# A change to a kernel

A Trainium2 kernel in raw Bass. Each change is traced through the code before it is run; then its result is given, and at the end why.

## The inputs

From the reference program:

~~~python
kernel_name = 'mk_adaln_ffn_d1_seqx_r4_36aad2'
~~~

The reference program's inputs, by name, type and shape:

~~~text
x: float32 [32, 64, 512]
itok_B_1_198: int32 [32]
L0_cond_weights: float32 [200, 64, 64]
L0_ffn_gate_W_packed: int32 [4096, 256]
L0_ffn_gate_scales: float32 [4096, 16]
L0_ffn_up_W_packed: int32 [4096, 256]
L0_ffn_up_scales: float32 [4096, 16]
L0_ffn_down_W_packed: int32 [512, 2048]
L0_ffn_down_scales: float32 [512, 128]
~~~

## The kernel

This version passes the check below.

~~~python
from contextlib import ExitStack
import concourse.bass as bass
from concourse import mybir
F32 = mybir.dt.float32
F16 = mybir.dt.float16
I32 = mybir.dt.int32
U16 = mybir.dt.uint16
U32 = mybir.dt.uint32
ALU = mybir.AluOpType
ACT = mybir.ActivationFunctionType
AX = mybir.AxisListType
P = 128
G = 4
R = 32
N = 512
LO_UP = 2.0 ** 11
H_EXP = 14
W_EXP = 12
INTER_EXP = -13
LEAST = 2.0 ** -100
EXP_BITS = 0x7F800000
GELU_C = 0.7978845608028654
GELU_A = 0.044715
CODE_MASK = 0x8E00
CODE_EXP = 14
def build(nc, x, itok, cond_w, gate_q, gate_s, up_q, up_s, down_q, down_s, out):
    B, C, H = x.shape
    SAMPLES, _, D = cond_w.shape
    MLP = gate_q.shape[0]
    TOK = B * D
    TG = TOK // N
    TT = TOK // P
    TPG = N // P
    KC = H // P
    SC = MLP // (2 * P)
    BG = 2 * G * KC
    BLK = 3 * BG
    PIECES = 6
    PB = BLK // PIECES
    PW = PB * R
    RING = TT // TPG
    SCALES = MLP * H // R // P
    HP = R // 2
    assert C == 64 and D == 64 and BG == 2 * H // R and TG == 4 and SC % 2 == 0
    ctx = ExitStack()
    with ctx:
        def sb(name, shape, dt):
            return ctx.enter_context(nc.sbuf_tensor(name, shape, dt))
        def sem(name):
            return ctx.enter_context(nc.semaphore(name))
        acc = sb("acc", [P, TT, H], F32)
        h_hi = sb("h_hi", [P, KC, TOK], F16)
        h_lo = sb("h_lo", [P, KC, TOK], F16)
        w_hi = sb("w_hi", [P, 2 * BLK, R], F16)
        w_lo = sb("w_lo", [P, 2 * BLK, R], F16)
        w_down_small = sb("w_down_small", [P, 2 * BG, R], F16)
        inter_hi = sb("inter_hi", [P, 2, 2, N], F16)
        inter_lo = sb("inter_lo", [P, 2, 2, N], F16)
        packed = sb("packed", [P, 2 * BLK, HP], I32)
        scales = sb("scales", [P, 2 * BLK], F32)
        shifted = sb("shifted", [P, 2, PB * HP], I32)
        codes = sb("codes", [P, 2, PB * HP], U16)
        w_row = sb("w_row", [P, PW], F32)
        w_col = sb("w_col", [P, 3, PW], F32)
        scale_now = sb("scale_now", [P, PB], F32)
        poly = sb("poly", [P, 2, N], F32)
        tanh = sb("tanh", [P, 2, N], F32)
        inter = sb("inter", [P, 2, N], F32)
        x_col = sb("x_col", [P, RING, 2, H], F32)
        h_full = sb("h_full", [P, KC, TOK], F32)
        all_scales = sb("all_scales", [P, 3, SCALES + 1], F32)
        w_max = sb("w_max", [P, 3], F32)
        w_top = sb("w_top", [P, 3], F32)
        w_factor = sb("w_factor", [P, 3], F32)
        h_max = sb("h_max", [P, TT // 2 + 1], F32)
        h_most = sb("h_most", [P, 1], F32)
        behind = sb("behind", [P, P], I32)
        identity = sb("identity", [P, P], F32)
        ones = sb("ones", [3, P], F32)
        w_largest = sb("w_largest", [3, 1], F32)
        w_diagonal = sb("w_diagonal", [3, 3], F32)
        h_largest = sb("h_largest", [1, 1], F32)
        h_top = sb("h_top", [P, 1], F32)
        h_factor = sb("h_factor", [P, 1], F32)
        gate_unit = sb("gate_unit", [P, 1], F32)
        down_unit = sb("down_unit", [P, 1], F32)
        h_square = sb("h_square", [P, 1], F32)
        w_product = sb("w_product", [P, 1], F32)
        mix = sb("mix", [P, TT, D], F32)
        mix_pair = sb("mix_pair", [P, TT, P // C, D], F32)
        who = sb("who", [P, B], I32)
        held = sb("held", [P, B], I32)
        chan = sb("chan", [P, TT], I32)
        row = sb("row", [P, TT], U32)
        bank = ctx.enter_context(nc.psum_tensor("bank", [P, 8, N], F32))
        rows_ps, all_ps = bank[:, 7, 0:P], bank[:, 7, P:P + 3]
        gate_ps = [bank[:, 0, :], bank[:, 2, :]]
        up_ps = [bank[:, 1, :], bank[:, 3, :]]
        x_loaded = [sem(f"x_loaded{t}") for t in range(TT // 2)]
        who_loaded = sem("who_loaded")
        chan_made = sem("chan_made")
        who_held = sem("who_held")
        row_made = sem("row_made")
        scales_loaded = sem("scales_loaded")
        least_set = sem("least_set")
        w_max_done = sem("w_max_done")
        behind_made = sem("behind_made")
        identity_made = sem("identity_made")
        w_max_turned = sem("w_max_turned")
        w_largest_done = sem("w_largest_done")
        w_diagonal_done = sem("w_diagonal_done")
        w_top_done = sem("w_top_done")
        w_power_done = sem("w_power_done")
        w_factor_done = sem("w_factor_done")
        h_full_done = sem("h_full_done")
        h_max_done = sem("h_max_done")
        h_most_done = sem("h_most_done")
        h_most_turned = sem("h_most_turned")
        h_largest_done = sem("h_largest_done")
        h_top_done = sem("h_top_done")
        h_power_done = sem("h_power_done")
        h_factor_done = sem("h_factor_done")
        unit_done = sem("unit_done")
        units_ready = sem("units_ready")
        w_small_done = sem("w_small_done")
        mix_cleared = sem("mix_cleared")
        mix_placed = sem("mix_placed")
        mix_loaded = [sem(f"mix_loaded{t}") for t in range(TT // 2)]
        packed_loaded = [[sem(f"packed_loaded{p}{k}") for k in range(3)] for p in range(2)]
        x_turned = sem("x_turned")
        h_ready = sem("h_ready")
        h_hi_done = sem("h_hi_done")
        h_scaled_done = sem("h_scaled_done")
        h_lo_done = sem("h_lo_done")
        shift_done = sem("shift_done")
        codes_done = sem("codes_done")
        scale_done = sem("scale_done")
        w_row_done = sem("w_row_done")
        w_col_done = sem("w_col_done")
        w_hi_done = sem("w_hi_done")
        w_lo_done = sem("w_lo_done")
        gate_ready = sem("gate_ready")
        up_ready = sem("up_ready")
        square_done = sem("square_done")
        poly_done = sem("poly_done")
        arg_done = sem("arg_done")
        tanh_done = sem("tanh_done")
        gelu_done = sem("gelu_done")
        inter_done = sem("inter_done")
        inter_hi_done = sem("inter_hi_done")
        inter_lo_done = sem("inter_lo_done")
        down_ready = sem("down_ready")
        acc_done = sem("acc_done")
        stored = sem("stored")
        x_tok = x.rearrange("(t b) c h -> t (b c) h", b=P // C)
        out_tok = out.rearrange("(t b) c h -> t (b c) h", b=P // C)
        LOADS = 2 * G
        def steps(eng, step):
            step(0, 0, 0, first=True)
            step(0, 0, 1, second=True)
            with eng.Fori(0, 2) as j:
                step(0, 1, j)
            with eng.Fori(1, SC // 2 - 1) as s:
                with eng.Fori(0, 2) as j:
                    step(s, 0, j)
                with eng.Fori(0, 2) as j:
                    step(s, 1, j)
            with eng.Fori(0, 2) as j:
                step(SC // 2 - 1, 0, j)
            with eng.Fori(0, 2) as j:
                step(SC // 2 - 1, 1, j, last=True)
        def number(s, par, j, q):
            return s * (2 * TG) + j * 2 + (par * TG + q)
        GATE, UP, DOWN = range(3)
        def stored_piece(t, slot, kind, half):
            if kind == DOWN:
                return t.rearrange("p (s n h o m) w -> p s n h o (m w)", s=2, n=3, h=2, o=1)[:, slot, kind, half]
            return t.rearrange("p (s n g c k) w -> p s n c g (k w)", s=2, n=3, c=2, k=KC)[:, slot, kind, half]
        def weight_piece(t, slot, kind, half):
            if kind == DOWN:
                return t.rearrange("p (s n h a k) r -> p s n h a k r", s=2, n=3, h=2, k=KC)[:, slot, kind, half]
            return t.rearrange("p (s n c k g) r -> p s n c g k r", s=2, n=3, c=2, k=KC)[:, slot, kind, half]
        def in_blocks(t):
            return t.rearrange("p (a k r) -> p a k r", k=KC, r=R)
        def piece(s, par, j, kind):
            return s * (2 * PIECES) + j * 3 + (par * PIECES + kind), par % 2, kind, j
        FIRST = [(0, 0, GATE, 0), (1, 0, UP, 0), (2, 0, GATE, 1), (3, 0, UP, 1),
                 (4, 0, DOWN, 0), (5, 0, DOWN, 1)]
        block = ctx.enter_context(nc.Block())
        @block.sync
        def _(sp):
            sp.dma_start(who[:, :], itok.rearrange("(o b) -> o b", o=1).to_broadcast([P, B])
                         ).then_inc(who_loaded, 16)
            def load(sc, par, kind):
                words, scale = ((gate_q, gate_s), (up_q, up_s), (down_q, down_s))[kind]
                rows = bass.ds(sc * (2 * P), 2 * P)
                blocks = slice(par * BLK + kind * BG, par * BLK + (kind + 1) * BG)
                run = 2 if kind == DOWN else KC
                for g in range(G):
                    to = slice(g * R, (g + 1) * R)
                    if kind == DOWN:
                        w_from = words[:, bass.ds(sc * (2 * G * HP) + g * 2 * HP, 2 * HP)]
                        s_from = scale[:, bass.ds(sc * (2 * G) + g * 2, 2)]
                    else:
                        w_from = words[rows, g * KC * HP:(g + 1) * KC * HP]
                        s_from = scale[rows, g * KC:(g + 1) * KC]
                    sp.dma_start(packed[to, blocks, :].rearrange("r (b k) w -> r b (k w)", k=run),
                                 w_from.rearrange("(b r) w -> r b w", r=R)).then_inc(packed_loaded[par][kind], 16)
                    sp.dma_start(scales[to, blocks].rearrange("r (b k) -> r b k", k=run),
                                 s_from.rearrange("(b r) k -> r b k", r=R)).then_inc(packed_loaded[par][kind], 16)
            def load_x(pair):
                tiles = slice(pair * 2, pair * 2 + 2)
                sp.dma_start(acc[:, tiles, :], x_tok[tiles].rearrange("t p h -> p t h")
                             ).then_inc(x_loaded[pair], 16)
            load_x(0)
            load_x(1)
            load_x(2)
            load(0, 0, GATE)
            load_x(3)
            load(0, 0, UP)
            for pair in range(4, TT // 2):
                sp.wait_ge(x_turned, (pair - 2) * 2)
                load_x(pair)
            load(0, 0, DOWN)
            for kind in (GATE, UP, DOWN):
                load(1, 1, kind)
            with sp.Fori(1, SC // 2) as s:
                for par in range(2):
                    sp.wait_ge(w_row_done, s * (2 * PIECES) - (1 - par) * PIECES)
                    for kind in (GATE, UP, DOWN):
                        load(s * 2 + par, par, kind)
            for t in range(TT):
                sp.wait_ge(acc_done, (SC - 1) * TT + t + 1)
                sp.dma_start(out_tok[t], acc[:, t, :]).then_inc(stored, 16)
            sp.wait_ge(stored, 16 * TT)
        @block.gpsimd
        def _(pool):
            for b in range(P // C):
                nc.gpsimd.iota(chan[b * C:(b + 1) * C, :], [[0, TT]], base=0,
                               channel_multiplier=1).then_inc(chan_made, 1)
            pool.wait_ge(chan_made, P // C)
            nc.gpsimd.iota(behind[:, :], [[1, P]], base=0, channel_multiplier=-1).then_inc(behind_made, 1)
            pool.wait_ge(row_made, 2)
            def gather(t):
                pool.indirect_dma_start(
                    out=mix[:, t, :], out_offset=None,
                    in_=cond_w.rearrange("s c d -> (s c) d"),
                    in_offset=bass.IndirectOffsetOnAxis(ap=row[:, t:t + 1], axis=0)
                ).then_inc(mix_loaded[t // 2], 16)
            def weights_lo(n, slot, kind, half):
                pool.wait_ge(w_hi_done, n + 1)
                nc.gpsimd.tensor_tensor(weight_piece(w_lo, slot, kind, half), in_blocks(w_col[:, kind, :]),
                                        weight_piece(w_hi, slot, kind, half),
                                        ALU.subtract).then_inc(w_lo_done, 1)
            def hidden_lo(t, kc):
                pool.wait_ge(h_scaled_done, (t - 1) * KC + kc + 1)
                part = (slice(None), kc, slice(t * N, (t + 1) * N))
                nc.gpsimd.tensor_tensor(h_lo[part], h_full[part], h_hi[part],
                                        ALU.subtract).then_inc(h_lo_done, 1)
            for t in range(TT):
                gather(t)
            weights_lo(*FIRST[0])
            weights_lo(*FIRST[1])
            pool.wait_ge(h_lo_done, KC)
            hidden_lo(1, 0)
            weights_lo(*FIRST[2])
            hidden_lo(1, 1)
            hidden_lo(1, 2)
            weights_lo(*FIRST[3])
            weights_lo(*FIRST[4])
            hidden_lo(1, 3)
            hidden_lo(2, 0)
            weights_lo(*FIRST[5])
            for kc in (1, 2, 3):
                hidden_lo(2, kc)
            for kc in range(KC):
                hidden_lo(3, kc)
            def step(s, par, j, first=False, second=False, last=False):
                if not last:
                    for kind in (GATE, UP, DOWN):
                        weights_lo(*piece(s, par + 1, j, kind))
            steps(pool, step)
        @block.scalar
        def _(act):
            for kind, scale in enumerate((gate_s, up_s, down_s)):
                act.dma_start(all_scales[:, kind, 0:SCALES],
                              scale.rearrange("(p n) k -> p (n k)", p=P)).then_inc(scales_loaded, 16)
            def turn_x(pair):
                act.wait_ge(x_loaded[pair], 16)
                if pair >= RING:
                    act.wait_ge(h_ready, pair - RING + 1)
                for i in range(2):
                    nc.scalar.activation(
                        x_col[:, pair % RING, i, :].rearrange("p (k g r) -> p g k r", k=KC, r=R),
                        acc[:, pair * 2 + i, :].rearrange("p (g k r) -> p g k r", k=KC, r=R),
                        ACT.Copy).then_inc(x_turned, 1)
            def keep_h(pair):
                act.wait_ge(h_ready, pair + 1)
                nc.scalar.activation(
                    h_full[:, :, pair * 2 * P:(pair + 1) * 2 * P].rearrange("p k (i t) -> p i k t", i=2),
                    bank[:, pair % 4 * 2:pair % 4 * 2 + 2, :].rearrange("p i (k t) -> p i k t", k=KC),
                    ACT.Copy).then_inc(h_full_done, 1)
            def weights_hi(n, slot, kind, half):
                act.wait_ge(w_col_done, n + 1)
                hi = weight_piece(w_hi, slot, kind, half)
                nc.scalar.activation(hi, in_blocks(w_col[:, kind, :]), ACT.Copy).then_inc(w_hi_done, 1)
                if kind == DOWN:
                    act.wait_ge(w_hi_done, n + 1)
                    nc.scalar.activation(
                        w_down_small[:, :, :].rearrange("p (s h a k) r -> p s h a k r", s=2, h=2, k=KC)[:, slot, half],
                        hi, ACT.Copy, scale=1.0 / LO_UP).then_inc(w_small_done, 1)
            def hidden_hi(t, kc):
                part = (slice(None), kc, slice(t * N, (t + 1) * N))
                nc.scalar.activation(h_hi[part], h_full[part], ACT.Copy,
                                     scale=h_factor[:, :]).then_inc(h_hi_done, 1)
                if t:
                    act.wait_ge(h_hi_done, t * KC + kc + 1)
                    nc.scalar.activation(h_full[part], h_full[part], ACT.Copy,
                                         scale=h_factor[:, :]).then_inc(h_scaled_done, 1)
            for pair in range(RING):
                turn_x(pair)
            for pair in range(TT // 2):
                keep_h(pair)
                if pair + RING < TT // 2:
                    turn_x(pair + RING)
                if pair == 2:
                    weights_hi(*FIRST[0])
            weights_hi(*FIRST[1])
            act.wait_ge(h_factor_done, 1)
            act.wait_ge(h_full_done, TT // 2)
            for kc in range(KC):
                hidden_hi(0, kc)
            hidden_hi(1, 0)
            weights_hi(*FIRST[2])
            hidden_hi(1, 1)
            hidden_hi(1, 2)
            weights_hi(*FIRST[3])
            left = {(0, 0): ([(1, 3)], [(2, 0)]), (0, 1): ([(2, 1)], [(2, 2), (2, 3)]),
                    (1, 0): ([(3, 0)], [(3, 1)]), (1, 1): ([(3, 2)], [(3, 3)])}
            act.wait_ge(units_ready, 1)
            def step(s, par, j, first=False, second=False, last=False):
                for q in range(2):
                    u = number(s, par, j, q)
                    for c in range(2):
                        act.wait_ge(gate_ready, u * 2 + (c + 1))
                        nc.scalar.activation(poly[:, c, :], gate_ps[c], ACT.Square,
                                             scale=gate_unit[:, :]).then_inc(square_done, 1)
                        if first and q == 0:
                            weights_hi(*FIRST[4 + c])
                        elif first:
                            weights_hi(*piece(s, par + 1, j, UP if c else GATE))
                        elif c == 1 and not last:
                            weights_hi(*piece(s, par + 1, j, DOWN if q else GATE))
                        act.wait_ge(arg_done, u * 2 + (c + 1))
                        nc.scalar.activation(tanh[:, c, :], tanh[:, c, :], ACT.Tanh).then_inc(tanh_done, 1)
                        if first:
                            for chunk in left[q, c][0]:
                                hidden_hi(*chunk)
                        act.wait_ge(inter_done, u * 2 + (c + 1))
                        if not first:
                            act.wait_ge(down_ready, u * TPG - TPG)
                        nc.scalar.activation(inter_hi[:, q, c, :], inter[:, c, :], ACT.Copy,
                                             scale=1.0 / LO_UP).then_inc(inter_hi_done, 1)
                        if first:
                            for chunk in left[q, c][1]:
                                hidden_hi(*chunk)
                    if first and q:
                        weights_hi(*piece(s, par + 1, j, DOWN))
                    elif not (first or last) and q == 0:
                        weights_hi(*piece(s, par + 1, j, UP))
            steps(act, step)
        @block.vector
        def _(dve):
            nc.vector.memset(mix_pair[:, :, :, :], 0.0).then_inc(mix_cleared, 1)
            dve.wait_ge(who_loaded, 16)
            nc.vector.tensor_scalar(held[:, :], who[:, :], 0.0, float(SAMPLES - 1), ALU.max,
                                    ALU.min).then_inc(who_held, 1)
            dve.wait_ge(who_held, 1)
            dve.wait_ge(chan_made, P // C)
            for b in range(P // C):
                half = slice(b * C, (b + 1) * C)
                nc.vector.scalar_tensor_tensor(row[half, :], held[half, :].rearrange("p (t b) -> p b t", b=P // C)[:, b],
                                               float(C), chan[half, :], ALU.mult, ALU.add).then_inc(row_made, 1)
            nc.vector.memset(all_scales[:, :, SCALES:], LEAST).then_inc(least_set, 1)
            nc.vector.memset(h_max[:, TT // 2:], LEAST).then_inc(least_set, 1)
            nc.vector.memset(ones[:, :], 1.0).then_inc(identity_made, 1)
            dve.wait_ge(behind_made, 1)
            nc.vector.tensor_scalar(identity[:, :], behind[:, :], 0.0, None, ALU.is_equal).then_inc(identity_made, 1)
            def unpack(n, slot, kind, half, loads):
                dve.wait_ge(packed_loaded[slot][kind], loads * (16 * LOADS))
                runs = 1 if kind == DOWN else G
                for t in range(2):
                    nc.vector.tensor_scalar(shifted[:, t, :].rearrange("p (a w) -> p a w", a=runs),
                                            stored_piece(packed, slot, kind, half), 28 - 4 * t, 3,
                                            ALU.logical_shift_left,
                                            ALU.arith_shift_right).then_inc(shift_done, 1)
            def mask(n, slot, kind, half):
                dve.wait_ge(shift_done, n * 2 + 2)
                nc.vector.tensor_scalar(codes[:, :, :],
                                        shifted[:, :, :].bitcast(U16).rearrange("p t (w e) -> p t w e", e=2)[:, :, :, 1],
                                        CODE_MASK, None, ALU.bitwise_and).then_inc(codes_done, 1)
                runs = 1 if kind == DOWN else G
                nc.vector.tensor_scalar(scale_now[:, :].rearrange("p (a k) -> p a k", a=runs),
                                        stored_piece(scales[:, :].unsqueeze(2), slot, kind, half),
                                        w_factor[:, kind:kind + 1], None, ALU.mult).then_inc(scale_done, 1)
            def scale(n, slot, kind, half):
                dve.wait_ge(codes_done, n + 1)
                dve.wait_ge(scale_done, n + 1)
                nc.vector.tensor_tensor(
                    w_row[:, :].rearrange("p (b i t) -> p t b i", t=2, i=HP),
                    codes[:, :, :].bitcast(F16).rearrange("p t (b i) -> p t b i", i=HP),
                    scale_now[:, :].unsqueeze(1).unsqueeze(3).to_broadcast([P, 2, PB, HP]),
                    ALU.mult).then_inc(w_row_done, 1)
            def turn(n, slot, kind, half, before=3):
                dve.wait_ge(w_row_done, n + 1)
                if before:
                    dve.wait_ge(w_lo_done, n - (before - 1))
                nc.vector.transpose(w_col[:, kind, :], w_row[:, :]).then_inc(w_col_done, 1)
            def first_piece(p, before=0):
                unpack(*p, 1)
                mask(*p)
                scale(*p)
                turn(*p, before)
            def largest_h(pair):
                dve.wait_ge(h_full_done, pair + 1)
                nc.vector.tensor_reduce(h_max[:, pair:pair + 1], h_full[:, :, pair * 2 * P:(pair + 1) * 2 * P],
                                        AX.XY, ALU.max, apply_absolute_value=True).then_inc(h_max_done, 1)
            def power(top, n, done):
                nc.vector.tensor_scalar(top[:, :].bitcast(I32), all_ps[:, 0:n].bitcast(I32), EXP_BITS, None,
                                        ALU.bitwise_and).then_inc(done, 1)
                dve.wait_ge(done, 1)
            def inverse(out, top, exp, done):
                nc.vector.tensor_scalar(out[:, :].bitcast(I32), top[:, :].bitcast(I32), -1.0,
                                        float((254 + exp) << 23), ALU.mult, ALU.add).then_inc(done, 1)
            def hidden_lo():
                for kc in range(KC):
                    part = (slice(None), kc, slice(0, N))
                    dve.wait_ge(h_hi_done, kc + 1)
                    nc.vector.scalar_tensor_tensor(h_lo[part], h_full[part], h_factor[:, :], h_hi[part],
                                                   ALU.mult, ALU.subtract).then_inc(h_lo_done, 1)
            def place_mix(pair):
                dve.wait_ge(mix_loaded[pair], 16 * 2)
                for b in range(P // C):
                    part = (slice(b * C, (b + 1) * C), slice(pair * 2, pair * 2 + 2))
                    nc.vector.tensor_copy(mix_pair[part + (b,)], mix[part]).then_inc(mix_placed, 1)
            dve.wait_ge(mix_cleared, 1)
            dve.wait_ge(scales_loaded, 16 * 3)
            dve.wait_ge(least_set, 2)
            nc.vector.tensor_reduce(w_max[:, :], all_scales[:, :, :], AX.X, ALU.max,
                                    apply_absolute_value=True).then_inc(w_max_done, 1)
            dve.wait_ge(w_max_turned, 1)
            nc.vector.tensor_reduce(w_largest[:, :], rows_ps[0:3], AX.X, ALU.max).then_inc(w_largest_done, 1)
            dve.wait_ge(w_largest_done, 1)
            nc.vector.tensor_scalar(w_diagonal[:, :], identity[0:3, 0:3], w_largest[:, :], None,
                                    ALU.mult).then_inc(w_diagonal_done, 1)
            place_mix(0)
            dve.wait_ge(w_top_done, 1)
            power(w_top, 3, w_power_done)
            inverse(w_factor, w_top, W_EXP + CODE_EXP, w_factor_done)
            dve.wait_ge(w_factor_done, 1)
            unpack(*FIRST[0], 1)
            mask(*FIRST[0])
            scale(*FIRST[0])
            place_mix(1)
            turn(*FIRST[0], 0)
            place_mix(2)
            first_piece(FIRST[1])
            for pair in range(3, TT // 2):
                place_mix(pair)
                if pair == 6:
                    unpack(*FIRST[2], 1)
                    mask(*FIRST[2])
                largest_h(pair - 3)
            for pair in range(TT // 2 - 3, TT // 2):
                largest_h(pair)
            dve.wait_ge(h_max_done, TT // 2)
            nc.vector.tensor_reduce(h_most[:, :], h_max[:, :], AX.X, ALU.max).then_inc(h_most_done, 1)
            nc.vector.tensor_scalar(w_product[:, :], w_top[:, 0:1], w_top[:, 1:2], w_top[:, 2:3],
                                    ALU.mult, ALU.mult).then_inc(unit_done, 1)
            scale(*FIRST[2])
            dve.wait_ge(h_most_turned, 1)
            nc.vector.tensor_reduce(h_largest[:, :], rows_ps[0:1], AX.X, ALU.max).then_inc(h_largest_done, 1)
            turn(*FIRST[2], 2)
            dve.wait_ge(h_top_done, 1)
            power(h_top, 1, h_power_done)
            inverse(h_factor, h_top, H_EXP, h_factor_done)
            nc.vector.tensor_scalar(gate_unit[:, :], h_top[:, :], w_top[:, 0:1], 2.0 ** -(H_EXP + W_EXP),
                                    ALU.mult, ALU.mult).then_inc(unit_done, 1)
            nc.vector.tensor_scalar(h_square[:, :], h_top[:, :], h_top[:, :], 2.0 ** -(INTER_EXP + W_EXP),
                                    ALU.mult, ALU.mult).then_inc(unit_done, 1)
            dve.wait_ge(unit_done, 3)
            nc.vector.tensor_tensor(down_unit[:, :], h_square[:, :], w_product[:, :], ALU.mult).then_inc(units_ready, 1)
            unpack(*FIRST[3], 1)
            dve.wait_ge(h_factor_done, 1)
            dve.wait_ge(units_ready, 1)
            hidden_lo()
            mask(*FIRST[3])
            scale(*FIRST[3])
            turn(*FIRST[3], 2)
            first_piece(FIRST[4])
            def gelu(n, c):
                dve.wait_ge(square_done, n)
                nc.vector.tensor_scalar(poly[:, c, :], poly[:, c, :], GELU_C * GELU_A, GELU_C,
                                        ALU.mult, ALU.add).then_inc(poly_done, 1)
                dve.wait_ge(poly_done, n)
                nc.vector.scalar_tensor_tensor(tanh[:, c, :], gate_ps[c], gate_unit[:, :], poly[:, c, :],
                                               ALU.mult, ALU.mult).then_inc(arg_done, 1)
                dve.wait_ge(tanh_done, n)
                nc.vector.scalar_tensor_tensor(tanh[:, c, :], tanh[:, c, :], 1.0, gate_ps[c],
                                               ALU.add, ALU.mult).then_inc(gelu_done, 1)
                dve.wait_ge(gelu_done, n)
                dve.wait_ge(up_ready, n)
                nc.vector.scalar_tensor_tensor(
                    inter[:, c, :], tanh[:, c, :], 0.5 * LO_UP * 2.0 ** (INTER_EXP - 2 * (H_EXP + W_EXP)),
                    up_ps[c], ALU.mult, ALU.mult).then_inc(inter_done, 1)
            def split_lo(n, q, c):
                dve.wait_ge(inter_hi_done, n)
                nc.vector.scalar_tensor_tensor(inter_lo[:, q, c, :], inter_hi[:, q, c, :], -LO_UP, inter[:, c, :],
                                               ALU.mult, ALU.add).then_inc(inter_lo_done, 1)
            def add_down(done, group, half):
                for i in (2 * half, 2 * half + 1):
                    dve.wait_ge(down_ready, done + (i + 1))
                    tile = acc[:, bass.ds(group * TPG + i, 1), :].rearrange("p o h -> p (o h)")
                    nc.vector.scalar_tensor_tensor(tile, bank[:, 4 + i, :], down_unit[:, :], tile,
                                                   ALU.mult, ALU.add).then_inc(acc_done, 1)
            def step(s, par, j, first=False, second=False, last=False):
                for q in range(2):
                    u = number(s, par, j, q)
                    group = j * 2 if q else j * -2 + 3
                    p, p_up = piece(s, par + 1, j, DOWN if q else GATE), piece(s, par + 1, j, UP)
                    loads = s + ((par + 1) // 2 + 1)
                    if first:
                        gelu(u * 2 + 1, 0)
                        split_lo(u * 2 + 1, q, 0)
                        if q:
                            add_down(u * TPG - TPG, group, 0)
                            first_piece(piece(s, par + 1, j, UP), 3)
                        else:
                            first_piece(FIRST[5], 1)
                        gelu(u * 2 + 2, 1)
                        split_lo(u * 2 + 2, q, 1)
                        if q:
                            first_piece(piece(s, par + 1, j, DOWN), 3)
                            add_down(u * TPG - TPG, group, 1)
                        else:
                            first_piece(piece(s, par + 1, j, GATE), 3)
                        continue
                    if not last:
                        unpack(*p, loads)
                    gelu(u * 2 + 1, 0)
                    if not last:
                        mask(*p)
                    split_lo(u * 2 + 1, q, 0)
                    add_down(u * TPG - TPG, group, 0)
                    if not last:
                        scale(*p)
                        turn(*p)
                        if q == 0:
                            unpack(*p_up, loads)
                    gelu(u * 2 + 2, 1)
                    if not last and q == 0:
                        mask(*p_up)
                    split_lo(u * 2 + 2, q, 1)
                    if not last and q == 0:
                        scale(*p_up)
                        turn(*p_up)
                    add_down(u * TPG - TPG, group, 1)
            steps(dve, step)
            add_down((SC * TG - 1) * TPG, TG - 1, 0)
            add_down((SC * TG - 1) * TPG, TG - 1, 1)
        @block.tensor
        def _(pe):
            def for_all(maxima, n, made, turned, top, top_made, done):
                pe.wait_ge(made, 1)
                nc.tensor.matmul(rows_ps[0:n], maxima[:, :], identity[:, :], start=True, stop=True).then_inc(turned, 1)
                pe.wait_ge(top_made, 1)
                nc.tensor.matmul(all_ps[:, 0:n], ones[0:n, :], top[:, :], start=True, stop=True).then_inc(done, 1)
            pe.wait_ge(identity_made, 2)
            for_all(w_max, 3, w_max_done, w_max_turned, w_diagonal, w_diagonal_done, w_top_done)
            for pair in range(TT // 2):
                pe.wait_ge(mix_placed, (pair + 1) * (P // C))
                if pair == 3:
                    pe.wait_ge(w_power_done, 1)
                if pair >= 4:
                    pe.wait_ge(h_full_done, pair - 3)
                for i in range(2):
                    pe.wait_ge(x_turned, pair * 2 + i + 1)
                    for kc in range(KC):
                        last = nc.tensor.matmul(
                            bank[:, pair % 4 * 2 + i, kc * P:(kc + 1) * P],
                            x_col[:, pair % RING, i, kc * P:(kc + 1) * P],
                            mix_pair[:, pair * 2 + i, :, :].rearrange("p b d -> p (b d)"),
                            start=True, stop=True)
                last.then_inc(h_ready, 1)
            pe.wait_ge(h_full_done, TT // 2)
            for_all(h_most, 1, h_most_done, h_most_turned, h_largest, h_largest_done, h_top_done)
            def thrice(ps, terms, h_before=None):
                for n, (a_hi, a_lo, b_hi, b_lo, b_hi_for_lo) in enumerate(terms):
                    if h_before is not None:
                        pe.wait_ge(h_lo_done, h_before + n + 1)
                    nc.tensor.matmul(ps, a_hi, b_hi, start=(n == 0), stop=False)
                    nc.tensor.matmul(ps, a_hi, b_lo, start=False, stop=False)
                    last = nc.tensor.matmul(ps, a_lo, b_hi_for_lo, start=False, stop=(n == len(terms) - 1))
                return last
            def gate_up(par, group, c, h_before=None):
                tokens = bass.ds(group * N, N)
                for n, (ps, ready) in enumerate(((gate_ps[c], gate_ready), (up_ps[c], up_ready))):
                    w = [v[:, :, :].rearrange("p (s n c k g) r -> p s n c k (g r)", s=2, n=3, c=2,
                                              k=KC)[:, par, n, c] for v in (w_hi, w_lo)]
                    thrice(ps, [(w[0][:, kc], w[1][:, kc], h_hi[:, kc, tokens], h_lo[:, kc, tokens],
                                 h_hi[:, kc, tokens]) for kc in range(KC)],
                           h_before if n == 0 else None).then_inc(ready, 1)
            def down(slot, q, half, freed):
                w = [v[:, :, :].rearrange("p (s n b c) r -> p s n c b r", s=2, n=3, c=2)[:, slot, DOWN]
                     for v in (w_hi, w_lo)]
                small = w_down_small[:, :, :].rearrange("p (s b c) r -> p s c b r", s=2, c=2)[:, slot]
                for i in (2 * half, 2 * half + 1):
                    if freed is not None:
                        pe.wait_ge(acc_done, freed + (i + 1))
                    tile = slice(i * P, (i + 1) * P)
                    thrice(bank[:, 4 + i, :],
                           [(inter_hi[:, q, c, tile], inter_lo[:, q, c, tile], w[0][:, c], w[1][:, c], small[:, c])
                            for c in range(2)]).then_inc(down_ready, 1)
            def step(s, par, j, first=False, second=False, last=False):
                for q in range(2):
                    u = number(s, par, j, q)
                    slot = par if q else (j if par else j * -1 + 1)
                    freed = None if first else u * TPG - 2 * TPG
                    follows = not (first and q == 0)
                    pe.wait_ge(w_lo_done, s * (2 * PIECES) + (par * PIECES + 2))
                    if follows:
                        pe.wait_ge(inter_done, u * 2 - 1)
                    gate_up(par, j * 2 + q, 0, (j * 2 + q) * KC if first or second else None)
                    if follows:
                        pe.wait_ge(inter_lo_done, u * 2)
                        if q:
                            pe.wait_ge(w_lo_done, s * (2 * PIECES) + (par + 1) * PIECES)
                            pe.wait_ge(w_small_done, s * 4 + (par + 1) * 2)
                        down(slot, 1 - q, 0, freed)
                        pe.wait_ge(inter_done, u * 2)
                    pe.wait_ge(w_lo_done, s * (2 * PIECES) + (par * PIECES + (4 if first else 5)))
                    gate_up(par, j * 2 + q, 1)
                    if follows:
                        down(slot, 1 - q, 1, freed)
            steps(pe, step)
            pe.wait_ge(inter_lo_done, SC * TG * 2)
            down(1, 1, 0, (SC * TG - 2) * TPG)
            down(1, 1, 1, (SC * TG - 2) * TPG)
_INS = ['x', 'itok_B_1_198', 'L0_cond_weights', 'L0_ffn_gate_W_packed', 'L0_ffn_gate_scales',
        'L0_ffn_up_W_packed', 'L0_ffn_up_scales', 'L0_ffn_down_W_packed', 'L0_ffn_down_scales']
def kernel(**inputs):
    import numpy as np
    import concourse.bacc as bacc
    from concourse.bass_utils import run_bass_kernel_spmd as run
    nc = bacc.Bacc("TRN2", target_bir_lowering=False, num_devices=1)
    arrays, args = {}, []
    for name in _INS:
        a = np.ascontiguousarray(inputs[name])
        arrays[name] = a
        args.append(nc.dram_tensor(name, a.shape, mybir.dt.from_np(a.dtype), kind="ExternalInput").ap())
    out = nc.dram_tensor("out", arrays['x'].shape, F32, kind="ExternalOutput").ap()
    build(nc, *args, out)
    return run(nc, [arrays], core_ids=[0]).results[0]["out"]
~~~

## The check

Each version is built for the chip and then run in the instruction-level simulator with its race detector on. The run must end, and the outputs must be finite and agree with the reference within bounds. A version can fail by a data race, a semaphore race, a deadlock, NaN or inf, wrong values, a read of memory that it has not written, or a refusal by the build. The simulator fills memory that was never written with NaN and refuses most reads of bytes that still belong to an earlier tile. The race detector takes semaphore waits and drains, with what follows from them, as order. Queue order serves between TensorE's matmuls and transposes, except in the row-tile case below; on another engine it does not order a compute instruction's write after an earlier compute instruction's read, whatever the distance. It also counts as data races, when nothing orders them, two engines on one PSUM bank and 32-partition quadrant, reads included; two matmuls from different row tiles of one tiling mode into one bank and quadrant; and two Pool instructions in which different Q7 cores both read or both write the same 16 partitions, the cores being counted from each operand's start partition. A wait on an engine's compute instruction covers its earlier compute instructions. Most reads of SBUF or PSUM bytes last written under another tensor's name are refused, padding included.

## Change 1, to the kernel above

~~~diff
--- before.py
+++ after.py
@@ -570,12 +570,16 @@
             add_down((SC * TG - 1) * TPG, TG - 1, 1)
         @block.tensor
         def _(pe):
+            def warm(count):
+                for _ in range(count):
+                    nc.tensor.matmul(bank[:, 4, 0:P], identity[:, :], identity[:, :], start=True, stop=True)
             def for_all(maxima, n, made, turned, top, top_made, done):
                 pe.wait_ge(made, 1)
                 nc.tensor.matmul(rows_ps[0:n], maxima[:, :], identity[:, :], start=True, stop=True).then_inc(turned, 1)
                 pe.wait_ge(top_made, 1)
                 nc.tensor.matmul(all_ps[:, 0:n], ones[0:n, :], top[:, :], start=True, stop=True).then_inc(done, 1)
             pe.wait_ge(identity_made, 2)
+            warm(14)
             for_all(w_max, 3, w_max_done, w_max_turned, w_diagonal, w_diagonal_done, w_top_done)
             for pair in range(TT // 2):
                 pe.wait_ge(mix_placed, (pair + 1) * (P // C))
@@ -593,7 +597,9 @@
                             start=True, stop=True)
                 last.then_inc(h_ready, 1)
             pe.wait_ge(h_full_done, TT // 2)
+            warm(14)
             for_all(h_most, 1, h_most_done, h_most_turned, h_largest, h_largest_done, h_top_done)
+            warm(14)
             def thrice(ps, terms, h_before=None):
                 for n, (a_hi, a_lo, b_hi, b_lo, b_hi_for_lo) in enumerate(terms):
                     if h_before is not None:
~~~

### Trace

1. The diff, hunk by hunk.
 - Hunk 1a adds `warm(count)`: fp32 matmuls, stationary `identity`, moving `identity`, output `bank[:, 4, 0:P]`, `start=True, stop=True`, with no increment.
 - Hunk 1b calls `warm(14)` after `pe.wait_ge(identity_made, 2)`, before the weight-side `for_all`.
 - Hunk 2 calls `warm(14)` after `pe.wait_ge(h_full_done, TT // 2)`, and again after the `h_most` `for_all`.

2. Sizes. TG = 4 and N = 512 give TOK = 2048, TT = 16, so TT // 2 = 8 pairs. PSUM has 8 banks of 512 fp32. The warm output is 128 partitions by 128 fp32, bytes 0 to 511 of bank 4: one bank, inside the tensor. Both operands are [128, 128] fp32 in SBUF, K = M = N = 128. TensorE writes PSUM only, and this does. The dtype pair matches the existing `for_all` matmul. No tensor is allocated. The build finds nothing to refuse here.

3. Is `identity` written before the first warm matmul? DVE increments `identity_made` once for `memset(ones)` and once for `tensor_scalar(identity..., ALU.is_equal)`. Only these two sites exist, so 2 requires both completed. The tensor_scalar covers all 128 by 128 elements, after `behind_made`. Values are 0.0 and 1.0; the product is finite. `identity` is never written afterwards, so no later writer races with the 42 added reads.

4. Who touches bank 4? `gate_ps` is banks 0 and 2, `up_ps` banks 1 and 3, `rows_ps` and `all_ps` bank 7. The mixing loop writes `pair % 4 * 2 + i`: pairs 0/4 take banks 0,1; pairs 1/5 take 2,3; pairs 2/6 take 4,5; pairs 3/7 take 6,7. `keep_h` on ScalarE reads the same banks. `down` writes `4 + i`, and `add_down` on DVE reads `4 + i`. So bank 4 has PE writers, ScalarE at pairs 2 and 6, and DVE in `add_down`.

5. First warm against those. Nothing precedes it on bank 4. Could ScalarE read bank 4 while it runs? `keep_h(2)` waits `h_ready >= 3`, incremented by the last matmul of pair 2, which follows the warm matmuls on PE. The Trainium skill's TensorE page says matmuls start and complete in program order, so that wait covers the warm writes. Pair 2 then overwrites with `start=True` in all four 128-column parts.

6. Second warm. Last foreign use of bank 4 before it is `keep_h(6)`, which increments `h_full_done` to 7. PE waits for 8, reached by `keep_h(7)`, a later ScalarE instruction, so the bank 4 read is complete. `h_full` already holds the data; nothing later wants the mixing result from PSUM. In a middle trip, pair 4 waits `h_full_done >= 1`, and no warm matmul lies in the loop.

7. Third warm. DVE at this time reads `rows_ps` for `h_largest` and `all_ps` in `power(h_top...)`, both bank 7, while warm writes bank 4: different banks, no collision. ScalarE is past all its mixing reads; its next PSUM read is `gate_ps[0]` after `gate_ready >= 1`. Could DVE's `add_down` meet the warm writes? Its first call waits `down_ready >= 1` (u = 1, TPG = 4, done = 0, i = 0), incremented by `down`'s last matmul for i = 0, issued after warm. That closes it.

8. Does warm damage an accumulation? `start=True` clears the written bits over all of bank 4 in the touched quadrants. No group is open in bank 4 at any of the three calls: before the loop, after it, and before `thrice`. `thrice` begins `start=(n == 0)`, covering all 512 columns, so identity data in columns 0 to 127 is overwritten before being added to `acc`. At the first and last `down`, the same start applies.

9. Row tiles. The `ones[0:n]` matmul with K = 3 and K = 1 may use a smaller row tile, but its output is `all_ps` in bank 7. All bank 4 matmuls have K = 128: warm, mixing, and `down` with `inter_hi[:, q, c, tile]`. No two row tiles meet there.

10. Semaphores and progress. Warm increments nothing, so `w_max_turned`, `w_top_done`, `h_most_turned` and `h_top_done` keep one increment each and every threshold stands. Warm waits for nothing, so no cycle can form; it merely delays PE. A delay does not change ordering, which rests on the same waits. Python scoping is plain: `warm` is defined before use and captures `bank` and `identity`.

11. Forecast. The riskiest access is the second warm's write of bank 4 after ScalarE's read at pair 6; `pe.wait_ge(h_full_done, TT // 2)` closes it. The later DVE read is closed by `down_ready`. No fault was found, and a pass is expected.

Verdict before the run: it passes the check (chance of passing: 96 in 100).

### Result

The version passed the check.

## Why change 1 passed

A near version failed with a data race:

~~~text
PsumBankConflict: PSUM bank conflict (core 0): DVE READ(bank) and the earlier PE WRITE(bank) both use PSUM bank 7, partitions 0-31, and nothing orders them: the earlier instruction is PE instruction #105 and engine DVE is only synchronized with PE instructions through #96.
Prior Instruction I-3093 :  PE Matmult out=[dt.float32@bank_set+3584:[[4096, 128], [1, 128]]] in=[dt.float32@identity_set:[[128, 128], [1, 128]], dt.float32@identity_set:[[128, 128], [1, 128]]] start_tensor_calc=True stop_tensor_calc=True tile_size=(128, 128) tile_position=(0, 0) 
[cut]
~~~

From that version to this one:

~~~diff
--- before.py
+++ after.py
@@ -573,5 +573,5 @@
             def warm(count):
                 for _ in range(count):
-                    nc.tensor.matmul(rows_ps, identity[:, :], identity[:, :], start=True, stop=True)
+                    nc.tensor.matmul(bank[:, 4, 0:P], identity[:, :], identity[:, :], start=True, stop=True)
             def for_all(maxima, n, made, turned, top, top_made, done):
                 pe.wait_ge(made, 1)
~~~

The tightest place is the third `warm(14)`, issued right after the `h_most` `for_all`. When `h_top_done` is raised, DVE runs `power(h_top, 1, h_power_done)`, which reads `all_ps` in bank 7, while PE goes on into `warm` with no wait between. The line that keeps them apart is `nc.tensor.matmul(bank[:, 4, 0:P], ...)`: bank 4 is not bank 7.

The near version wrote `rows_ps`, and its message shows a PE write at element 3584 = 7 × 512, which is bank 7. Counting PE matmuls: 14 + 2 + 64 + 14 + 2 = 96, so #96 is the matmul that raises `h_top_done`, and #105 is the ninth of the third warm. The DVE read is likely the one in `power`; its instruction is cut from the message. The columns differ (`rows_ps` 0 to 127, `all_ps` from 128), but the Trainium skill's PSUM page, like the message, goes by bank and quadrant.

In bank 4, `pe.wait_ge(h_full_done, TT // 2)` covers the ScalarE reads before the second warm, later `h_ready` and `down_ready` increments cover the warm writes before other engines read, and `start=(n == 0)` discards the warm data.

On a chip. No chip run of this version is shown, and a pass in the simulator leaves that open.

The trace in hindsight. The forecast was right. Step 7 decided it: it set DVE's read of `all_ps` in bank 7 against the warm writes in bank 4, and the near version brings that read and those writes into one bank. Step 7 also counts the `rows_ps` read for `h_largest` as concurrent with the third warm, which is wrong: PE waits for `h_largest_done` before the second matmul of `for_all`, so that read is complete before the third warm starts. This slip does not change the result. Step 3 speaks of "the 42 added reads"; 42 is the number of added matmuls, each naming `identity` twice, so there are 84 operand reads. That changes nothing, as `identity` has no later writer. Step 11 calls the second warm the riskiest access; the near version shows the third as the one with no wait behind it. Apart from that slip, the bank, wait and `start` facts of steps 4 to 8 recount correctly. The pass bears out step 10's claim that the thresholds stand.

To carry over. When filler matmuls are added after a matmul whose semaphore releases a reader on another engine, check that their output bank differs from the bank being read, since different columns of one bank and quadrant still conflict.
